# A change to a kernel

A Trainium2 kernel in raw Bass. Each change is traced through the code before it is run; then its result is given, and at the end why.

## The inputs

The reference program's inputs, by name, type and shape:

~~~text
x: float32 [32, 256, 256]
ctx_512: float32 [32, 77, 128]
L0_attn_W_theta: float32 [64, 256]
L0_attn_W_phi: float32 [64, 256]
L0_attn_W_g: float32 [256, 256]
L0_xattn_Wq: float32 [256, 1024]
L0_xattn_Wk: float32 [128, 1024]
L0_xattn_Wv: float32 [128, 1024]
L0_xattn_Wo: float32 [1024, 256]
L0_xattn_bo: float32 [256]
L0_ffn_router_indices: int32 [512, 2]
L0_ffn_routing_weights: float32 [512, 8]
L0_ffn_gate_up_proj: float32 [8, 256, 512]
L0_ffn_gate_up_proj_bias: float32 [8, 512]
L0_ffn_down_proj: float32 [8, 256, 256]
L0_ffn_down_proj_bias: float32 [8, 256]
L1_attn_Wq: float32 [256, 256]
L1_attn_Wk: float32 [256, 256]
L1_attn_Wv: float32 [256, 256]
L1_attn_Wg: float32 [256, 256]
L1_attn_Wgt: float32 [256, 16]
L1_attn_Wo: float32 [256, 256]
L1_xattn_Wq: float32 [256, 256]
L1_xattn_bq: float32 [256]
L1_xattn_Wk: float32 [128, 256]
L1_xattn_bk: float32 [256]
L1_xattn_Wv: float32 [128, 256]
L1_xattn_bv: float32 [256]
L1_ffn_gate_weight: float32 [8, 256]
L1_ffn_ln_gamma: float32 [256]
L1_ffn_ln_beta: float32 [256]
L1_ffn_wi: float32 [8, 256, 1024]
L1_ffn_wo: float32 [8, 1024, 256]
L1_ffn_conf_w1: float32 [128, 256]
L1_ffn_conf_b1: float32 [128]
L1_ffn_conf_w2: float32 [1, 128]
L1_ffn_conf_b2: float32 [1]
L1_ffn_comp_w: float32 [1, 256]
L1_ffn_comp_b: float32 [1]
~~~

## The kernel

This version passes the check below. Parts that the changes do not touch are left out, as marked.

~~~python
from contextlib import ExitStack
import concourse.bass as bass
from concourse import mybir
ALU = mybir.AluOpType
ACT = mybir.ActivationFunctionType
AX = mybir.AxisListType
F32 = mybir.dt.float32
BF16 = mybir.dt.bfloat16
I32 = mybir.dt.int32
P = 128
B, T, D = 32, 256, 256
# ... lines 12 to 20 stand in the diff
        def psum(name, shape):
            return ctx.enter_context(nc.psum_tensor("A_" + name, shape, F32))
        def sem(name):
            return ctx.enter_context(nc.semaphore("A_" + name))
# ... lines 25 to 58 stand in the diff
            def copy_x(p, i, first):
                if not first:
                    pool.wait_ge(uT_done, p - 1)
                for c in range(2):
                    nc.gpsimd.tensor_copy(xn[:, i, c], res[:, p * 2 + c]).then_inc(xn_ready, 1)
            router.numbers(nc).then_inc(numbers, 1)
            for p in range(2):
                pool.wait_ge(x_loaded, 16 * p + 16)
                copy_x(p, p, True)
            with pool.Fori(1, NP // 2) as j:
                for i in range(2):
                    pool.wait_ge(x_loaded, j * 32 + (i + 1) * 16)
# ... lines 71 to 88 stand in the diff
            def transpose_theta(p):
                pe.wait_ge(tp_ready, p + 1)
                for t in range(NT):
# ... lines 92 to 97 stand in the diff
                                                start=t == 0, stop=t == NT - 1)
                last.then_inc(uT_done, 1)
            def transpose_u(p):
                pe.wait_ge(uT_ready, p + 1)
                pe.wait_ge(tT_ready, p + 1)
                for k in range(KD):
                    last = nc.tensor.transpose(ps_ut[:, k * L2:(k + 1) * L2], uT[:, k * P:(k + 1) * P], ident[:])
                last.then_inc(u_done, 1)
            def v_mm(p):
                pe.wait_ge(u_ready, p + 1)
                for k in range(KD):
                    last = nc.tensor.matmul(ps_v[:, 0:D], u[:, k], g_w[:, k], start=k == 0, stop=k == KD - 1)
                last.then_inc(v_done, 1)
            def out_mm(p, i):
                pe.wait_ge(v_ready, p + 1)
                pe.wait_ge(out_added, p)
                for t in range(NT):
                    for c in range(2):
# ... lines 116 to 142 stand in the diff
            v_mm(NP - 1)
# ... lines 144 to 153 stand in the diff
            def copy_uT(p):
                act.wait_ge(uT_done, p + 1)
                nc.scalar.activation(uT[:], ps_uT[:, 0:D], ACT.Copy).then_inc(uT_ready, 1)
            def copy_u(p):
                act.wait_ge(u_done, p + 1)
                nc.scalar.activation(u[:].rearrange("p k l -> p (k l)"), ps_ut[:, 0:KD * L2], ACT.Copy).then_inc(u_ready, 1)
            def copy_v(p):
                act.wait_ge(v_done, p + 1)
# ... lines 162 to 172 stand in the diff
                step(j * 2 + 2, 0)
            copy_theta(NP - 1, 1)
            copy_uT(NP - 1)
            copy_u(NP - 1)
            copy_v(NP - 1)
        @block.vector
        def _(dve):
            def copy_tp(p):
                dve.wait_ge(tp_done, p + 1)
                nc.vector.tensor_copy(tp[:], ps_tp[:]).then_inc(tp_ready, 1)
# ... lines 183 to 196 left out
def cross_attention_weights(nc, ctx, inner):
    shapes = {"wq": [P, KD, inner], "wk": [P, inner], "wv": [P, inner], "wo": [P, inner // P, D], "bo": [P, D]}
    w = {k: ctx.enter_context(nc.sbuf_tensor("B_" + k, shape, F32)) for k, shape in shapes.items()}
    return w, ctx.enter_context(nc.semaphore("B_w_loaded"))
def load_cross_attention_weights(sp, w, w_loaded, i):
    sp.dma_start(w["wq"][:], i["L0_xattn_Wq"].rearrange("(k p) n -> p k n", p=P)).then_inc(w_loaded, 16)
    sp.dma_start(w["wk"][:], i["L0_xattn_Wk"]).then_inc(w_loaded, 16)
    sp.dma_start(w["wv"][:], i["L0_xattn_Wv"]).then_inc(w_loaded, 16)
    sp.dma_start(w["wo"][:], i["L0_xattn_Wo"].rearrange("(k p) n -> p k n", p=P)).then_inc(w_loaded, 16)
    sp.dma_start(w["bo"][:], i["L0_xattn_bo"].rearrange("(a n) -> a n", a=1).partition_broadcast(P)).then_inc(w_loaded, 16)
def cross_attention(nc, res, ident, half, eps, ctxT, ctx_loaded, w, w_loaded):
    H, HD, S = 16, 64, ctxT.shape[2]
    INNER = H * HD
    MT = INNER // P
    Q = 4
    HQ = H // Q
    KB = 3
    G = 32
    U = T // (2 * G)
    GROUPS = [range(0, 3), range(3, 6), range(6, 8)]
    NQ = MT // 2
    with ExitStack() as ctx:
        def sb(name, shape, dt=F32):
            return ctx.enter_context(nc.sbuf_tensor("B_" + name, shape, dt))
        def psum(name, shape):
            return ctx.enter_context(nc.psum_tensor("B_" + name, shape, F32))
        wq, wk, wv, wo, bo = (w[k] for k in ("wq", "wk", "wv", "wo", "bo"))
# ... lines 224 to 227 left out
        xn = sb("xn", [P, NT, D])
        xT = sb("xT", [P, KD, T])
        qT = sb("qT", [P, MT, T])
        ctx_k = sb("ctx_k", [P, 2, S])
        ctx_v = sb("ctx_v", [P, KB * G])
# ... lines 233 to 243 stand in the diff
            return ctx.enter_context(nc.semaphore("B_" + name))
        stats, stats_seen, aggr, var_eps, rstd_ready, xn_ready, resid_ready, ctxk_ready, ctxv_ready, pads_ready, seen = map(
            sem, "stats stats_seen aggr var_eps rstd_ready xn_ready resid_ready ctxk_ready ctxv_ready pads_ready seen".split())
        s_done, av_done, q_done, k_done, v_done, xT_done, w_done = map(
# ... lines 248 to 255 stand in the diff
            def norm_scale(b):
                pool.wait_ge(aggr, b + 1)
                nc.gpsimd.tensor_tensor(veps[:], mv[:, :, 1], eps[:], ALU.add).then_inc(var_eps, 1)
                pool.wait_ge(var_eps, b + 1)
                nc.gpsimd.tensor_tensor(rstd[:], veps[:], half[:], ALU.pow).then_inc(rstd_ready, 1)
            def keep_residual(b):
                pool.wait_ge(xn_ready, b + 1)
# ... lines 263 to 265 left out
            def stage_keys(j, b, first=False):
                if not first:
                    pool.wait_ge(k_done, j * 3)
                    pool.sem_inc(seen)
                nc.gpsimd.tensor_copy(ctx_k[:], ctxT[:, b:b + 2] if first else ctxT[:, bass.ds(b, 2)]).then_inc(ctxk_ready, 1)
            def stage_values(b, first=False):
                if not first:
                    pool.wait_ge(v_done, b * 2)
                    pool.sem_inc(seen)
                nc.gpsimd.tensor_copy(ctx_v[:, 0:S], ctxT[:, b]).then_inc(ctxv_ready, 1)
# ... lines 276 to 280 left out
            nc.gpsimd.memset(prob[:], 0.0).then_inc(pads_ready, 1)
# ... lines 282 to 292 left out
        def _(pe):
            def transpose_x(b, bank):
                pe.wait_ge(xn_ready, b + 1)
                for k in range(KD):
                    for t in range(NT):
                        last = nc.tensor.transpose(ps_m[:, bank, k * T + t * P:k * T + (t + 1) * P],
                                                   xn[:, t, k * P:(k + 1) * P], ident[:])
                last.then_inc(xT_done, 1)
# ... lines 301 to 305 left out
            def project_q(n, bank):
                for i in range(2):
                    m = 2 * n + i
                    for k in range(KD):
                        last = nc.tensor.matmul(ps_m[:, bank, i * T:(i + 1) * T], wq[:, k, m * P:(m + 1) * P], xT[:, k],
                                                start=k == 0, stop=k == KD - 1)
                last.then_inc(q_done, 1)
            def project_v(kb, bank, col, last):
                for q in range(Q):
                    mm = nc.tensor.matmul(ps_m[q * G:(q + 1) * G, bank, col:col + HQ * HD], ctx_v[:, kb * G:(kb + 1) * G],
# ... lines 316 to 330 stand in the diff
                        for q in range(Q):
                            for c in range(2):
                                rows = slice(c * HD, (c + 1) * HD)
                                last = nc.tensor.matmul(ps_s[u % 2][q * G:(q + 1) * G, c, col:col + S],
                                                        qT[rows, r * Q + q, (2 * u + g) * G:(2 * u + g + 1) * G],
                                                        kT[rows, r * Q + q, par], start=True, stop=True)
                last.then_inc(s_done, 1)
            def values(b, par):
                pe.wait_ge(pT_ready, b * U + U)
                pe.wait_ge(v_ready, b * 2 + 2)
                for r in range(2):
                    for kb in range(KB):
                        for q in range(Q):
                            rows = slice(q * G, (q + 1) * G)
                            for c in range(2):
                                last = nc.tensor.matmul(ps_m[c * HD:(c + 1) * HD, q, r * T:(r + 1) * T], v[rows, par, kb, 2 * r + c],
# ... lines 347 to 356 stand in the diff
                if prev:
                    pe.wait_ge(res_ready, b * 2 - 3)
                project_v(0, 0, 0, False)
                project_v(1, 0, HQ * HD, True)
                if prev:
                    pe.wait_ge(res_ready, b * 2 - 2)
                project_v(2, 1, 0, True)
            def project_keys(j):
                pe.wait_ge(ctxk_ready, j + 1)
                project_k(0, 3)
                pe.wait_ge(xT_ready, j * 2 + 1)
# ... lines 368 to 370 left out
            def project_queries(b, keys):
                pe.wait_ge(xT_ready, b + 1)
                for n in range(NQ):
                    if n >= 2:
                        pe.wait_ge(q_ready, b * NQ + (n - 1))
# ... lines 376 to 405 stand in the diff
                project_k(g, g)
            transpose_x(0, 3)
            pe.wait_ge(k_ready, 3)
            pe.wait_ge(xT_ready, 1)
# ... lines 410 to 412 left out
                project_q(n, 2 + n % 2)
            project_values(0, False)
            pe.wait_ge(q_ready, NQ)
# ... lines 416 to 434 stand in the diff
                ms = GROUPS[g]
                act.wait_ge(k_done, j * 3 + (g + 1))
                nc.scalar.activation(kT[:, ms[0]:ms[-1] + 1].rearrange("p m b s -> p (m b s)"), ps_m[:, bank, 0:len(ms) * 2 * S],
                                     ACT.Copy).then_inc(k_ready, 1)
# ... lines 439 to 443 left out
            def copy_x(b, bank):
                act.wait_ge(xT_done, b + 1)
                nc.scalar.activation(xT[:].rearrange("p k t -> p (k t)"), ps_m[:, bank], ACT.Copy).then_inc(xT_ready, 1)
            def copy_v(b, par, bank0, bank1):
                act.wait_ge(v_done, b * 2 + 1)
                nc.scalar.activation(v[:, par, 0:2].rearrange("p a h d -> p (a h d)"), ps_m[:, bank0], ACT.Copy).then_inc(v_ready, 1)
                act.wait_ge(v_done, b * 2 + 2)
                nc.scalar.activation(v[:, par, 2].rearrange("p h d -> p (h d)"), ps_m[:, bank1, 0:HQ * HD], ACT.Copy)\
# ... lines 452 to 471 stand in the diff
                    copy_q(nb)
                    copy_v(nb, 1 - par, 0, 1)
                    exponential(nb, 0)
            for g in range(3):
                copy_k(0, g, g)
            copy_x(0, 3)
# ... lines 478 to 489 left out
        def _(dve):
            def norm_stats(b):
                for t in range(NT):
                    last = nc.vector.bn_stats(st[:, t], res[:, b, t])
                last.then_inc(stats, 1)
                dve.wait_ge(stats, b + 1)
                dve.sem_inc(stats_seen)
                for t in range(NT):
                    last = nc.vector.bn_aggr(mv[:, t], st[:, t])
                last.then_inc(aggr, 1)
            def norm_apply(b):
                dve.wait_ge(rstd_ready, b + 1)
                dve.wait_ge(xT_done, b)
                dve.wait_ge(resid_ready, b)
                for t in range(NT):
                    last = nc.vector.tensor_scalar(xn[:, t], res[:, b, t], mv[:, t, 0:1], rstd[:, t:t + 1],
                                                   ALU.subtract, ALU.mult)
                last.then_inc(xn_ready, 1)
            def shift(b, u):
                sc = ps_s[u % 2][:, :, 0:HQ * S].rearrange("p g (h k) -> p g h k", k=S)
                m = mx[:, u % 2].rearrange("p (g h) -> p g h", g=2)
# ... lines 511 to 520 stand in the diff
                nc.vector.reciprocal(rinv[:, u], rsum[:, u]).then_inc(inv_ready, 1)
                dve.wait_ge(inv_ready, b * U + u + 1)
                nc.vector.tensor_tensor(p, p, rinv[:, u].unsqueeze(2).to_broadcast([P, 2 * HQ, S]), ALU.mult).then_inc(prob_ready, 1)
                dve.wait_ge(prob_ready, b * U + u + 1)
                if not first:
# ... lines 526 to 551 stand in the diff
                    shift(nb, 1)
# ... lines 553 to 567 stand in the diff
def expert_ffn(nc, res, ident, half, idx_d, rw_d, wgu_d, bgu_d, wdn_d, bdn_d, prefetch):
    E, NTOK = wgu_d.shape[0], idx_d.shape[0]
    TI = NTOK // P
    NB = NTOK // T
    with ExitStack() as ctx:
        def sb(name, shape, dt=F32):
            return ctx.enter_context(nc.sbuf_tensor("C_" + name, shape, dt))
        def psum(name, shape):
            return ctx.enter_context(nc.psum_tensor("C_" + name, shape, F32))
# ... lines 577 to 592 left out
        xn = sb("xn", [P, TI, D])
        xT = sb("xT", [P, KD, NTOK])
# ... lines 595 to 600 left out
        def sem(name):
            return ctx.enter_context(nc.semaphore("C_" + name))
        in_loaded, gu_loaded0, gu_loaded1, dn_loaded0, dn_loaded1, step, stats, aggr, var_eps, rstd_ready, xn_ready = map(
            sem, "in_loaded gu_loaded0 gu_loaded1 dn_loaded0 dn_loaded1 step stats aggr var_eps rstd_ready xn_ready".split())
        xT_done, xT_ready, coef_ready, cT_done, cT_ready, bias_done, acc_init = map(
            sem, "xT_done xT_ready coef_ready cT_done cT_ready bias_done acc_init".split())
        h_done, h_read, sig_ready, inter_step, inter_ready, d_done, d_read = map(
            sem, "h_done h_read sig_ready inter_step inter_ready d_done d_read".split())
# ... lines 609 to 769 left out
RET_H, RET_D = 16, 16
RET_U = 4
# ... lines 772 to 782 left out
def retention_weights(nc, ctx):
# ... lines 784 to 786 left out
    return w, ctx.enter_context(nc.semaphore("D_w_loaded"))
# ... lines 788 to 792 left out
def gated_retention(nc, res, ident, half, eps, w, w_loaded, prefetch):
    H, HD, U = RET_H, RET_D, RET_U
    HT = H // 2
    with ExitStack() as ctx:
        def sb(name, shape, dt=F32):
            return ctx.enter_context(nc.sbuf_tensor("D_" + name, shape, dt))
        def psum(name, shape):
            return ctx.enter_context(nc.psum_tensor("D_" + name, shape, F32))
        wqk, wvg, wgt, wo, upto, after, head_mask, block_mask, sel, nsel = (w[k] for k in (
# ... lines 802 to 817 left out
        xn = sb("xn", [P, NT, D])
        xT = sb("xT", [P, KD, T])
# ... lines 820 to 845 left out
        oT = sb("oT", [P, 2, T])
# ... lines 847 to 861 left out
        def sem(name):
            return ctx.enter_context(nc.semaphore("D_" + name))
        set_ready, stats, seen, aggr, var_eps, rstd_ready, xn_ready, resid_ready = map(
            sem, "set_ready stats seen aggr var_eps rstd_ready xn_ready resid_ready".split())
        xT_done, qk_done, vg_done, z_done, bc_done, bcT_done, qkT_done, qdT_done = map(
# ... lines 867 to 869 left out
        xT_ready, qk_raw, vg_raw, ssq_ready, ze_ready, zl_ready, dec_ready, qkT_ready, qdT_ready = map(
            sem, "xT_ready qk_raw vg_raw ssq_ready ze_ready zl_ready dec_ready qkT_ready qdT_ready".split())
        exp_ready, oT_ready, osq_ready, o_ready, eg_ready, yT_ready, norm_step = map(
# ... lines 873 to 875 left out
        y_step, y_ready, sg_ready, res_ready = map(sem, "y_step y_ready sg_ready res_ready".split())
# ... lines 877 to 967 left out
        def _(pe):
            def transpose_x(b):
                pe.wait_ge(xn_ready, b + 1)
                for k in range(KD):
                    for t in range(NT):
                        last = nc.tensor.transpose(ps_f[0][:, k * T + t * P:k * T + (t + 1) * P],
                                                   xn[:, t, k * P:(k + 1) * P], ident[:])
                last.then_inc(xT_done, 1)
            def project(b, t, w, bank, done):
                for k in range(KD):
                    last = nc.tensor.matmul(ps_f[bank][:], xT[:, k, t * P:(t + 1) * P], w[:, k], start=k == 0, stop=k == KD - 1)
                last.then_inc(done, 1)
# ... lines 980 to 1021 left out
            def values(b, n):
# ... lines 1023 to 1155 left out
        def _(act):
            def exponential(b, n):
                act.wait_ge(e_done, b * U + n + 1)
                nc.scalar.activation(dexp[:, n % 2], ps_e[:].rearrange("p a n -> p (a n)"), ACT.Exp).then_inc(exp_ready, 1)
            def copy_x(b):
                act.wait_ge(xT_done, b + 1)
                nc.scalar.activation(xT[:].rearrange("p k t -> p (k t)"), ps_f[0][:], ACT.Copy).then_inc(xT_ready, 1)
# ... lines 1163 to 1262 left out
        def _(dve):
            def norm_stats(b):
                for t in range(NT):
                    last = nc.vector.bn_stats(st[:, t], res[:, b, t])
                last.then_inc(stats, 1)
                dve.wait_ge(stats, b + 1)
                dve.sem_inc(seen)
                for t in range(NT):
                    last = nc.vector.bn_aggr(mv[:, t], st[:, t])
                last.then_inc(aggr, 1)
# ... lines 1273 to 1404 left out
    S = w["bv"].shape[0]
    sp.dma_start(w["bv"][:, 0:D], i["L1_xattn_bv"].rearrange("(a n) -> a n", a=1).partition_broadcast(S)).then_inc(w_loaded, 16)
def cross_attention_and_tokens(nc, res, ident, ones, ctxT, w, w_loaded, logits, tok_scale, gate_bias, gammaT, betaT, gateT, x5_d, fin_late, x5_late, out_late, out):
    S = ctxT.shape[2]
# ... lines 1409 to 1411 left out
    with ExitStack() as ctx:
        def sb(name, shape, dt=F32):
            return ctx.enter_context(nc.sbuf_tensor("E_" + name, shape, dt))
        def psum(name, shape):
            return ctx.enter_context(nc.psum_tensor("E_" + name, shape, F32))
# ... lines 1417 to 1437 left out
        xn = sb("xn", [P, NT, D])
        xT = sb("xT", [P, KD, T])
# ... lines 1440 to 1444 left out
        prob = sb("prob", [P, NT, S])
# ... lines 1446 to 1459 left out
        set_ready, bias_ready, stats, seen, aggr, var_eps, rstd_ready, xn_ready, resid_ready, ctx_ready = map(
            sem, "set_ready bias_ready stats seen aggr var_eps rstd_ready xn_ready resid_ready ctx_ready".split())
        xT_done, k_done, kq_done, v_done, s_done, pT_done, o_done = map(
# ... lines 1463 to 1465 left out
        xT_ready, k_ready, kq_ready, v_ready, max_ready, exp_ready, pT_ready, inv_ready, res_ready = map(
# ... lines 1467 to 1521 left out
            def body(b, att, nxt, nxt2, sums, x5):
                if nxt2:
                    stage_context(b + 2)
                if nxt2 or sums:
                    norm_scale(b + 2, 0 if nxt2 else 1, 2 if sums else 1)
                if sums:
                    x5_scales(b - 1, b + 2, first=not x5)
                if nxt2:
                    keep_residual(b + 2)
# ... lines 1531 to 1542 left out
        def _(pe):
            def transpose_x(b):
                pe.wait_ge(xn_ready, b + 1)
                for k in range(KD):
                    for t in range(NT):
                        last = nc.tensor.transpose(ps_x[:, k, t * P:(t + 1) * P], xn[:, t, k * P:(k + 1) * P], ident[:])
                last.then_inc(xT_done, 1)
# ... lines 1550 to 1560 left out
            def project_v(b):
                pe.wait_ge(v_ready, b)
                nc.tensor.matmul(ps_v[0:S, 0:D + E], ctx_cur[:], wv[:], start=True, stop=True).then_inc(v_done, 1)
            def scores(b):
# ... lines 1565 to 1579 left out
            def values(b):
                pe.wait_ge(pT_ready, b + 1)
                pe.wait_ge(v_ready, b + 1)
                pe.wait_ge(res_ready, b * NT)
                for t in range(NT):
                    last = nc.tensor.matmul(ps_o[:, t, 0:D + E], pT[:, t], v[:], start=True, stop=True)
                last.then_inc(o_done, 1)
# ... lines 1587 to 1621 left out
        def _(act):
            def copy_x(b):
                act.wait_ge(xT_done, b + 1)
                nc.scalar.activation(xT[:], ps_x[:], ACT.Copy).then_inc(xT_ready, 1)
# ... lines 1626 to 1633 left out
            def exponential(b):
                act.wait_ge(max_ready, b + 1)
                for t in range(NT):
                    nc.scalar.activation(prob[:, t], s_out[:, t, 0:S], ACT.Exp, bias=nmx[:, t:t + 1],
                                         accum_out=rsum[:, t:t + 1]).then_inc(exp_ready, 1)
# ... lines 1639 to 1668 left out
        def _(dve):
            def norm_stats(first, last_of):
                for i, b in enumerate((first, last_of)):
                    if b is not None:
                        for t in range(NT):
                            last = nc.vector.bn_stats(st[:, i, t], res[:, b, t])
                last.then_inc(stats, 1)
# ... lines 1676 to 1763 left out
        def sb(name, shape, dt=F32):
            return ctx.enter_context(nc.sbuf_tensor("R_" + name, shape, dt))
# ... lines 1766 to 1787 left out
def route(nc, ones, logits, tok_scale, gate_bias, before, table, capacity, xg, router, prefetch):
# ... lines 1789 to 1792 left out
    with ExitStack() as ctx:
        def sb(name, shape, dt=F32):
            return ctx.enter_context(nc.sbuf_tensor("G_" + name, shape, dt))
        def sem(name):
# ... lines 1797 to 1801 left out
        first = sb("first", [P, NTILE])
# ... lines 1803 to 1806 left out
        prob = sb("prob", [P, NTILE])
# ... lines 1808 to 1918 left out
def moe_ffn(nc, ident, half, gammaT, betaT, table, x5_d, xg, wi, wo, w_in, wi_d, wo_d, out, x5_late, out_late, capacity):
    E, _, I = wi_d.shape
    NTOK = x5_d.shape[0]
# ... lines 1922 to 1924 left out
    with ExitStack() as ctx:
        def sb(name, shape, dt=F32):
            return ctx.enter_context(nc.sbuf_tensor("H_" + name, shape, dt))
        def psum(name, shape):
            return ctx.enter_context(nc.psum_tensor("H_" + name, shape, F32))
        def sem(name):
            return ctx.enter_context(nc.semaphore("H_" + name))
# ... lines 1932 to 1946 left out
        stats, seen, aggr, var_eps, rstd_ready, ng_ready, xT_done, tok_ready, h_done, h_ready, d_done, sum_ready, fin_ready = map(
# ... lines 1948 to 1992 left out
            def body(e, u, more, more2):
                if more:
                    norm_scale(e * 2 + 1, EPS)
                norm_scale(e * 2 + 2 if more else E * 2 - 1, EPS / 4)
                keep_slots(e, u)
                if more2:
                    gather(e + 2, u, None)
                scatter(e)
# ... lines 2001 to 2013 left out
            def transpose(e):
                pe.wait_ge(ng_ready, e + 1)
                for k in range(KD):
                    for t in range(TI):
                        last = nc.tensor.transpose(ps_x[k][:, t * P:(t + 1) * P], ng[:, t, k * P:(k + 1) * P], ident[:])
                last.then_inc(xT_done, 1)
# ... lines 2020 to 2037 left out
            def body(e, u, j, first=False, more=True):
                pe.wait_ge(w_in[u], j * 32 + 32)
                pe.wait_ge(tok_ready, e + 1)
                for m in range(MI):
                    hidden(e, u, m, first)
                down(e, u, first, range(TI // 2))
                if more:
                    transpose(e + 1)
                down(e, u, first, range(TI // 2, TI))
# ... lines 2047 to 2061 left out
            def body(e, more):
                for m in range(MI):
                    act.wait_ge(h_done, e * MI + m + 1)
                    nc.scalar.activation(hT[:, m], ps_h[m % 2][:], ACT.Gelu).then_inc(h_ready, 1)
                if more:
                    tokens(e + 1)
# ... lines 2068 to 2118 left out
def program(nc, i, out):
    with ExitStack() as ctx:
        res = ctx.enter_context(nc.sbuf_tensor("res", [P, B, NT, D], F32))
        ident = ctx.enter_context(nc.sbuf_tensor("ident", [P, P], F32))
# ... lines 2123 to 2125 left out
        NTOK, E = B * T, i["L1_ffn_wi"].shape[0]
        router = RouterNumbers(nc, ctx, NTOK // P, E, CAPACITY)
        ctxT = ctx.enter_context(nc.sbuf_tensor("ctxT", [P, B, i["ctxT"].shape[2]], F32))
        set_ready = ctx.enter_context(nc.semaphore("set_ready"))
        ctx_loaded = ctx.enter_context(nc.semaphore("ctx_loaded"))
        with nc.Block() as block:
            @block.gpsimd
            def _(pool):
# ... lines 2134 to 2137 left out
                nc.gpsimd.affine_select(out=ident[:], in_=ones[:], compare_op=ALU.is_equal, fill=0.0, base=0,
                                        pattern=[[-1, P]], channel_multiplier=1)
        with ExitStack() as cross:
            w, w_loaded = cross_attention_weights(nc, cross, i["L0_xattn_Wk"].shape[1])
# ... lines 2142 to 2148 stand in the diff
        gammaT = ctx.enter_context(nc.sbuf_tensor("gammaT", [P, KD], F32))
        betaT = ctx.enter_context(nc.sbuf_tensor("betaT", [P, KD], F32))
        fin_late = ctx.enter_context(nc.sbuf_tensor("fin_late", [P, 4, NT, D], F32))
        x5_late, out_late = (ctx.enter_context(nc.semaphore(name)) for name in ("x5_late", "out_late"))
# ... lines 2153 to 2178 left out
        I = wi_d.shape[2]
        xg = ctx.enter_context(nc.sbuf_tensor("xg", [P, 2, CAPACITY // P, D], F32))
        wi = ctx.enter_context(nc.sbuf_tensor("wi", [P, 2, KD, I], F32))
        wo = ctx.enter_context(nc.sbuf_tensor("wo", [P, 2, I // P, D], F32))
# ... lines 2183 to 2187 left out
        moe_ffn(nc, ident, half, gammaT, betaT, table, x5_d, xg, wi, wo, w_in, wi_d, wo_d, out, x5_late, out_late, CAPACITY)
CAPACITY = 512
def kernel(**inputs):
    import ml_dtypes
    import numpy as np
    import concourse.bacc as bacc
# ... lines 2194 to 2203 stand in the diff
    arrays["L0_ffn_gate_up"] = np.concatenate([w[..., ::2], w[..., 1::2]], -1)
    arrays["L0_ffn_gate_up_bias"] = np.concatenate([bias[:, ::2], bias[:, 1::2]], -1).reshape(len(bias), -1, P).transpose(2, 0, 1)
    for k in ("L1_xattn_bq", "L1_xattn_Wk", "L1_xattn_bk", "L1_xattn_Wv", "L1_xattn_bv", "L1_ffn_ln_gamma", "L1_ffn_ln_beta",
              "L1_ffn_wi", "L1_ffn_wo"):
        arrays[k] = given[k]
    arrays["L1_xattn_WvT"] = given["L1_xattn_Wv"].T
# ... lines 2210 to 2224 left out
    arrays = {k: np.ascontiguousarray(a) for k, a in arrays.items()}
# ... lines 2226 to 2230 left out
~~~

## The check

Each version is built for the chip and then run in the instruction-level simulator with its race detector on. The run must end, and the outputs must be finite and agree with the reference within bounds. A version can fail by a data race, a semaphore race, a deadlock, NaN or inf, wrong values, a read of memory that it has not written, or a refusal by the build. The simulator fills memory that was never written with NaN and refuses most reads of bytes that still belong to an earlier tile.

## Change 1, to the kernel above

~~~diff
--- before.py
+++ after.py
@@ -12,9 +12,10 @@
 NT = T // P
 KD = D // P
 LATENT = 64
-def linear_attention(nc, res, ident, x_in, wthT, wphT, wgT, prefetch, router):
+def linear_attention(nc, res, ident, x_in, xT_in, tp_in, wgT, prefetch, router):
     L2 = 2 * LATENT
     NP = B // 2
+    XB = 4
     with ExitStack() as ctx:
         def sb(name, shape, dt=F32):
             return ctx.enter_context(nc.sbuf_tensor("A_" + name, shape, dt))
@@ -25,34 +26,41 @@
         tp_w = sb("tp_w", [P, KD, L2])
         g_w = sb("g_w", [P, KD, D])
         xn = sb("xn", [P, 2, 2, NT, D])
-        xT = sb("xT", [P, 2, KD, T])
+        xT = sb("xT", [P, XB, 2, KD, T])
         tp = sb("tp", [P, NT, 2, 2, LATENT])
         thetaT = sb("thetaT", [L2, 2, T])
         uT = sb("uT", [L2, D])
         u = sb("u", [P, KD, L2])
         v = sb("v", [L2, D])
-        ps_xT = psum("ps_xT", [P, 2, KD, T])
         ps_tp = psum("ps_tp", [P, NT, 2, 2, LATENT])
         ps_uT = psum("ps_uT", [L2, 512])
         ps_ut = psum("ps_ut", [P, 512])
         ps_v = psum("ps_v", [L2, 512])
         ps_out = psum("ps_out", [P, 2, NT, D])
-        weights, x_loaded, xn_ready, xT_done, xT_ready, tp_done, tp_ready = map(
-            sem, "weights x_loaded xn_ready xT_done xT_ready tp_done tp_ready".split())
+        tp_loaded, g_loaded, x_loaded, xT_loaded0, xT_loaded1, xn_ready, tp_done, tp_ready = map(
+            sem, "tp_loaded g_loaded x_loaded xT_loaded0 xT_loaded1 xn_ready tp_done tp_ready".split())
+        xT_loaded = (xT_loaded0, xT_loaded1)
         tT_done, tT_ready, uT_done, uT_ready, u_done, u_ready, v_done, v_ready, out_done, out_added = map(
             sem, "tT_done tT_ready uT_done uT_ready u_done u_ready v_done v_ready out_done out_added".split())
         numbers = sem("numbers")
         block = ctx.enter_context(nc.Block())
         @block.sync
         def _(sp):
-            sp.dma_start(tp_w[:, :, 0:LATENT], wthT.rearrange("(k p) l -> p k l", p=P)).then_inc(weights, 16)
-            sp.dma_start(tp_w[:, :, LATENT:L2], wphT.rearrange("(k p) l -> p k l", p=P)).then_inc(weights, 16)
-            for c in range(NP):
-                if c:
-                    sp.wait_ge(x_loaded, 16 * c)
-                sp.dma_start(res[:, 2 * c:2 * c + 2], x_in[2 * c:2 * c + 2].rearrange("b (t p) d -> p b t d", p=P)).then_inc(x_loaded, 16)
-                if c == 0:
-                    sp.dma_start(g_w[:], wgT.rearrange("(k p) l -> p k l", p=P)).then_inc(weights, 16)
+            def load_xT(p):
+                sp.dma_start(xT[:, p % XB], xT_in[p]).then_inc(xT_loaded[p % 2], 16)
+            sp.dma_start(tp_w[:], tp_in).then_inc(tp_loaded, 16)
+            load_xT(0)
+            sp.dma_start(res[:, 0:2], x_in[:, 0:2]).then_inc(x_loaded, 16)
+            load_xT(1)
+            sp.dma_start(g_w[:], wgT.rearrange("(k p) l -> p k l", p=P)).then_inc(g_loaded, 16)
+            for p in range(1, NP):
+                sp.wait_ge(x_loaded, 16 * p)
+                sp.dma_start(res[:, 2 * p:2 * p + 2], x_in[:, 2 * p:2 * p + 2]).then_inc(x_loaded, 16)
+                if p + 1 < NP:
+                    sp.wait_ge(xT_loaded[(p + 1) % 2], 16 * ((p + 1) // 2))
+                    if p + 1 >= XB:
+                        sp.wait_ge(tp_done, p + 2 - XB)
+                    load_xT(p + 1)
             prefetch(sp)
         @block.gpsimd
         def _(pool):
@@ -71,18 +79,12 @@
                     copy_x(j * 2 + i, i, False)
         @block.tensor
         def _(pe):
-            def transpose_x(p, i):
-                for c in range(2):
-                    pe.wait_ge(xn_ready, p * 2 + (c + 1))
+            def project(p, slot, c, turn):
+                if c == 0:
+                    pe.wait_ge(xT_loaded[slot % 2], turn)
+                for t in range(NT):
                     for k in range(KD):
-                        for t in range(NT):
-                            last = nc.tensor.transpose(ps_xT[:, c, k, t * P:(t + 1) * P], xn[:, i, c, t, k * P:(k + 1) * P], ident[:])
-                    last.then_inc(xT_done, 1)
-            def project(p, c):
-                pe.wait_ge(xT_ready, p * 2 + (c + 1))
-                for t in range(NT):
-                    for k in range(KD):
-                        last = nc.tensor.matmul(ps_tp[:, t, :, c], xT[:, c, k, t * P:(t + 1) * P],
+                        last = nc.tensor.matmul(ps_tp[:, t, :, c], xT[:, slot, c, k, t * P:(t + 1) * P],
                                                 tp_w[:, k].rearrange("p (s l) -> p s l", s=2), start=k == 0, stop=k == KD - 1)
                 if c == 1:
                     last.then_inc(tp_done, 1)
@@ -92,6 +94,7 @@
                     last = nc.tensor.transpose(ps_ut[:, D + t * P:D + (t + 1) * P], tp[:, t, 0].rearrange("p c l -> p (c l)"), ident[:])
                 last.then_inc(tT_done, 1)
             def uT_mm(p, i):
+                pe.wait_ge(xn_ready, p * 2 + 2)
                 for t in range(NT):
                     for c in range(2):
                         last = nc.tensor.matmul(ps_uT[c * LATENT:(c + 1) * LATENT, 0:D], tp[:, t, 1, c], xn[:, i, c, t],
@@ -116,27 +119,36 @@
                         rows = slice(c * LATENT, (c + 1) * LATENT)
                         last = nc.tensor.matmul(ps_out[:, c, t], thetaT[rows, i, t * P:(t + 1) * P], v[rows], start=True, stop=True)
                 last.then_inc(out_done, 1)
-            def step(p, i, first=False):
-                transpose_x(p + 1, 1 - i)
+            def step(p, slot, turn, first=False):
+                i = slot % 2
                 uT_mm(p, i)
-                if not first:
+                if first:
+                    pe.wait_ge(tp_ready, p + 1)
+                else:
                     out_mm(p - 1, 1 - i)
-                project(p + 1, 0)
+                project(p + 1, (slot + 1) % XB, 0, turn)
                 transpose_u(p)
-                project(p + 1, 1)
+                project(p + 1, (slot + 1) % XB, 1, turn)
+                if first:
+                    pe.wait_ge(g_loaded, 16)
                 v_mm(p)
                 transpose_theta(p + 1)
-            pe.wait_ge(weights, 48)
-            transpose_x(0, 0)
-            project(0, 0)
-            project(0, 1)
+            pe.wait_ge(tp_loaded, 16)
+            project(0, 0, 0, 16)
+            project(0, 0, 1, 16)
             transpose_theta(0)
-            step(0, 0, first=True)
-            step(1, 1)
-            with pe.Fori(1, NP // 2 - 1) as j:
-                step(j * 2, 0)
-                step(j * 2 + 1, 1)
-            step(NP - 2, 0)
+            step(0, 0, 16, first=True)
+            step(1, 1, 32)
+            step(2, 2, 32)
+            step(3, 3, 48)
+            with pe.Fori(1, NP // XB - 1) as j:
+                step(j * 4, 0, j * 32 + 16)
+                step(j * 4 + 1, 1, j * 32 + 32)
+                step(j * 4 + 2, 2, j * 32 + 32)
+                step(j * 4 + 3, 3, j * 32 + 48)
+            step(NP - 4, 0, NP * 8 - 16)
+            step(NP - 3, 1, NP * 8)
+            step(NP - 2, 2, NP * 8)
             uT_mm(NP - 1, 1)
             out_mm(NP - 2, 0)
             transpose_u(NP - 1)
@@ -144,10 +156,6 @@
             out_mm(NP - 1, 1)
         @block.scalar
         def _(act):
-            def copy_x(p):
-                for c in range(2):
-                    act.wait_ge(xT_done, p * 2 + (c + 1))
-                    nc.scalar.activation(xT[:, c], ps_xT[:, c], ACT.Copy).then_inc(xT_ready, 1)
             def copy_theta(p, i):
                 act.wait_ge(tT_done, p + 1)
                 nc.scalar.activation(thetaT[:, i], ps_ut[:, D:D + T], ACT.Copy).then_inc(tT_ready, 1)
@@ -162,11 +170,9 @@
                 nc.scalar.activation(v[:], ps_v[:, 0:D], ACT.Copy, scale=D ** -0.5).then_inc(v_ready, 1)
             def step(p, i):
                 copy_theta(p, i)
-                copy_x(p + 1)
                 copy_uT(p)
                 copy_u(p)
                 copy_v(p)
-            copy_x(0)
             step(0, 0)
             with act.Fori(0, NP // 2 - 1) as j:
                 step(j * 2 + 1, 1)
@@ -233,11 +239,11 @@
         kT = sb("kT", [P, MT, 2, S])
         v = sb("v", [P, 2, KB, HQ, HD])
         mx = sb("mx", [P, 2, 2 * HQ])
-        prob = sb("prob", [P, 2, 2, HQ, KB * G])
+        prob = sb("prob", [P, U, 2, HQ, KB * G])
         rsum = sb("rsum", [P, U, 2 * HQ])
         rinv = sb("rinv", [P, U, 2 * HQ])
         pT = sb("pT", [P, KB, 2, 2 * U, 2, G])
-        oT = sb("oT", [P, MT, T])
+        oT = sb("oT", [P, Q, 2, T])
         ps_s = [psum(f"ps_s{i}", [P, 2, 512]) for i in range(2)]
         ps_m = psum("ps_m", [P, 4, 512])
         def sem(name):
@@ -248,8 +254,8 @@
             sem, "s_done av_done q_done k_done v_done xT_done w_done".split())
         exp_ready, pT_ready, oT_ready, q_ready, k_ready, v_ready, xT_ready = map(
             sem, "exp_ready pT_ready oT_ready q_ready k_ready v_ready xT_ready".split())
-        max_ready, sub_ready, sum_ready, inv_ready, prob_ready, res_ready, pe_seen = map(
-            sem, "max_ready sub_ready sum_ready inv_ready prob_ready res_ready pe_seen".split())
+        max_ready, sub_ready, sum_ready, inv_ready, prob_ready, res_ready = map(
+            sem, "max_ready sub_ready sum_ready inv_ready prob_ready res_ready".split())
         block = ctx.enter_context(nc.Block())
         @block.gpsimd
         def _(pool):
@@ -316,15 +322,7 @@
                                           wv[:].rearrange("p (r q n) -> p q r n", r=2, q=Q)[:, q], start=True, stop=True)
                 if last:
                     mm.then_inc(v_done, 1)
-            def project_values(b, bank0, bank1, free0, free1):
-                pe.wait_ge(ctxv_ready, b + 1)
-                free0()
-                project_v(0, bank0, 0, False)
-                project_v(1, bank0, HQ * HD, True)
-                free1()
-                project_v(2, bank1, 0, True)
             def scores(u, par):
-                pe.sem_inc(pe_seen)
                 for g in range(2):
                     for r in range(2):
                         col = (2 * g + r) * S
@@ -347,10 +345,12 @@
                                                         pT[rows, kb, c, :, r], start=kb == 0, stop=kb == KB - 1)
                 last.then_inc(av_done, 1)
             def project_out(b, t, bank):
-                pe.wait_ge(oT_ready, b * 2 + 2)
-                for m in range(MT):
-                    last = nc.tensor.matmul(ps_m[:, bank, 0:D], oT[:, m, t * P:(t + 1) * P], wo[:, m],
-                                            start=m == 0, stop=m == MT - 1)
+                for q in range(Q):
+                    if t == 0 and q % 2 == 0:
+                        pe.wait_ge(oT_ready, b * 2 + 1 + q // 2)
+                    for r in range(2):
+                        last = nc.tensor.matmul(ps_m[:, bank, 0:D], oT[:, q, r, t * P:(t + 1) * P], wo[:, r * Q + q],
+                                                start=q + r == 0, stop=q + r == Q)
                 last.then_inc(w_done, 1)
             def project_values(b, prev):
                 pe.wait_ge(ctxv_ready, b + 1)
@@ -376,30 +376,33 @@
                     elif keys is not None:
                         pe.wait_ge(k_ready, keys * 3 + 2 + n)
                     project_q(n, 2 + n % 2)
-            def body(b, par, prev=True, keys=None, more=True):
-                nb = b + 1
+            def body(b):
+                nb, prev, more = b + 1, b > 0, b + 1 < B
+                keys = nb // 2 if more and nb % 2 == 0 else None
                 pe.wait_ge(sub_ready, b * U + 1)
-                scores(2, par)
+                scores(2, b % 2)
                 pe.wait_ge(sub_ready, b * U + 2)
-                scores(3, par)
+                scores(3, b % 2)
                 if prev:
                     project_out(b - 1, 0, 0)
+                if more:
+                    transpose_x(nb, 2)
+                if prev:
                     project_out(b - 1, 1, 1)
                 if more:
-                    transpose_x(nb, 2)
                     if keys is not None:
                         project_keys(keys)
                     project_queries(nb, keys)
                     project_values(nb, prev)
                     pe.wait_ge(sub_ready, b * U + 3)
                     pe.wait_ge(q_ready, nb * NQ + NQ)
-                    scores(0, 1 - par)
+                    scores(0, nb % 2)
                     pe.wait_ge(sub_ready, b * U + 4)
-                    scores(1, 1 - par)
+                    scores(1, nb % 2)
                     pe.wait_ge(v_ready, nb * 2 + 2)
                 else:
                     pe.wait_ge(res_ready, b * 2)
-                values(b, par)
+                values(b, b % 2)
             pe.wait_ge(w_loaded, 80)
             pe.wait_ge(ctxk_ready, 1)
             for g in range(3):
@@ -416,19 +419,14 @@
             scores(0, 0)
             scores(1, 0)
             pe.wait_ge(v_ready, 2)
-            body(0, 0, prev=False)
-            body(1, 1, keys=1)
-            with pe.Fori(1, B // 2 - 1) as j:
-                body(j * 2, 0)
-                body(j * 2 + 1, 1, keys=j + 1)
-            body(B - 2, 0)
-            body(B - 1, 1, more=False)
+            for b in range(B):
+                body(b)
             project_out(B - 1, 0, 0)
             project_out(B - 1, 1, 1)
         @block.scalar
         def _(act):
             def exponential(b, u):
-                p = prob[:, u % 2].rearrange("p g h k -> p (g h) k")[:, :, 0:S]
+                p = prob[:, u].rearrange("p g h k -> p (g h) k")[:, :, 0:S]
                 act.wait_ge(sub_ready, b * U + u + 1)
                 nc.scalar.activation(p, p, ACT.Exp, scale=HD ** -0.5).then_inc(exp_ready, 1)
             def copy_k(j, g, bank):
@@ -452,20 +450,21 @@
                     .then_inc(v_ready, 1)
             def copy_oT(b):
                 act.wait_ge(av_done, b + 1)
-                for r in range(2):
-                    nc.scalar.activation(oT[:, 4 * r:4 * r + 4], ps_m[:, :, r * T:(r + 1) * T], ACT.Copy).then_inc(oT_ready, 1)
+                for i in range(2):
+                    banks = slice(2 * i, 2 * i + 2)
+                    nc.scalar.activation(oT[:, banks], ps_m[:, banks].rearrange("p q (r t) -> p q r t", r=2), ACT.Copy)\
+                        .then_inc(oT_ready, 1)
             def body(b, par, prev=True, keys=None, more=True):
                 nb = b + 1
                 if prev:
                     copy_oT(b - 1)
                 exponential(b, 1)
                 exponential(b, 2)
+                exponential(b, 3)
                 if more:
                     copy_x(nb, 2)
                 if keys is not None:
                     copy_k(keys, 0, 3)
-                exponential(b, 3)
-                if keys is not None:
                     copy_k(keys, 1, 2)
                     copy_k(keys, 2, 3)
                 if more:
@@ -511,10 +510,10 @@
                 dve.wait_ge(s_done, b * U + u + 1)
                 nc.vector.tensor_reduce(m, sc, AX.X, ALU.max).then_inc(max_ready, 1)
                 dve.wait_ge(max_ready, b * U + u + 1)
-                nc.vector.tensor_tensor(prob[:, u % 2, :, :, 0:S], sc, m.unsqueeze(3).to_broadcast([P, 2, HQ, S]),
+                nc.vector.tensor_tensor(prob[:, u, :, :, 0:S], sc, m.unsqueeze(3).to_broadcast([P, 2, HQ, S]),
                                         ALU.subtract).then_inc(sub_ready, 1)
             def normalise(b, u, first=False):
-                p = prob[:, u % 2].rearrange("p g h k -> p (g h) k")[:, :, 0:S]
+                p = prob[:, u].rearrange("p g h k -> p (g h) k")[:, :, 0:S]
                 dve.wait_ge(exp_ready, b * U + u + 1)
                 nc.vector.tensor_reduce(rsum[:, u], p, AX.X, ALU.add).then_inc(sum_ready, 1)
                 dve.wait_ge(sum_ready, b * U + u + 1)
@@ -526,26 +525,26 @@
                     dve.wait_ge(av_done, b)
                 for c in range(2):
                     last = nc.vector.transpose(pT[:, :, c, 2 * u:2 * u + 2].rearrange("p a g r j -> p (g r) a j"),
-                                               prob[:, u % 2, c].rearrange("p h (a j) -> p h a j", j=G))
+                                               prob[:, u, c].rearrange("p h (a j) -> p h a j", j=G))
                 last.then_inc(pT_ready, 1)
             def add_out(b, t):
                 dve.wait_ge(w_done, b * 2 + t + 1)
                 nc.vector.tensor_tensor(res[:, b, t], res[:, b, t], ps_m[:, t, 0:D], ALU.add).then_inc(res_ready, 1)
-            def body(b, first=False, more=True):
+            def body(b, first=False, more=True, stats=True):
                 nb = b + 1
-                if more:
-                    norm_stats(nb)
-                normalise(b, 0, first)
-                normalise(b, 1, first)
                 if more:
                     norm_apply(nb)
                 shift(b, 2)
                 shift(b, 3)
+                normalise(b, 0, first)
+                normalise(b, 1, first)
                 normalise(b, 2, first)
                 if not first:
                     dve.wait_ge(resid_ready, b)
                     add_out(b - 1, 0)
                     add_out(b - 1, 1)
+                if stats:
+                    norm_stats(nb + 1)
                 normalise(b, 3, first)
                 if more:
                     shift(nb, 0)
@@ -553,15 +552,14 @@
             dve.wait_ge(pads_ready, 2)
             norm_stats(0)
             norm_apply(0)
+            norm_stats(1)
             shift(0, 0)
             shift(0, 1)
             body(0, first=True)
-            body(1)
-            with dve.Fori(1, B // 2 - 1) as j:
-                body(j * 2)
-                body(j * 2 + 1)
-            body(B - 2)
-            body(B - 1, more=False)
+            with dve.Fori(1, B - 2) as b:
+                body(b)
+            body(B - 2, stats=False)
+            body(B - 1, more=False, stats=False)
             dve.wait_ge(resid_ready, B)
             for t in range(NT):
                 add_out(B - 1, t)
@@ -2142,7 +2140,7 @@
             def prefetch_cross(sp):
                 sp.dma_start(ctxT[:], i["ctxT"].rearrange("b p s -> p b s")).then_inc(ctx_loaded, 16)
                 load_cross_attention_weights(sp, w, w_loaded, i)
-            linear_attention(nc, res, ident, i["x"], i["L0_attn_W_thetaT"], i["L0_attn_W_phiT"], i["L0_attn_W_gT"], prefetch_cross, router)
+            linear_attention(nc, res, ident, i["x"], i["xT"], i["L0_attn_tp"], i["L0_attn_W_gT"], prefetch_cross, router)
             cross_attention(nc, res, ident, half, eps, ctxT, ctx_loaded, w, w_loaded)
         before = ctx.enter_context(nc.sbuf_tensor("before", [P, P], F32))
         gateT = ctx.enter_context(nc.sbuf_tensor("gateT", [P, KD, E], F32))
@@ -2194,10 +2192,13 @@
     from concourse.bass_utils import run_bass_kernel_spmd
     nc = bacc.Bacc("TRN2", target_bir_lowering=False, num_devices=1)
     given = {k: np.asarray(v) for k, v in inputs.items()}
-    arrays = {k: given[k] for k in ("x", "L0_xattn_Wq", "L0_xattn_Wk", "L0_xattn_Wv", "L0_xattn_Wo", "L0_xattn_bo")}
+    arrays = {k: given[k] for k in ("L0_xattn_Wq", "L0_xattn_Wk", "L0_xattn_Wv", "L0_xattn_Wo", "L0_xattn_bo")}
     arrays["ctxT"] = given["ctx_512"].transpose(0, 2, 1)
-    for k in ("L0_attn_W_theta", "L0_attn_W_phi", "L0_attn_W_g"):
-        arrays[k + "T"] = given[k].T
+    arrays["x"] = given["x"].reshape(B, NT, P, D).transpose(2, 0, 1, 3)
+    arrays["xT"] = given["x"].reshape(B // 2, 2, T, KD, P).transpose(0, 4, 1, 3, 2)
+    tp = np.concatenate([given["L0_attn_W_theta"], given["L0_attn_W_phi"]], 0)
+    arrays["L0_attn_tp"] = tp.T.reshape(KD, P, 2 * LATENT).transpose(1, 0, 2)
+    arrays["L0_attn_W_gT"] = given["L0_attn_W_g"].T
     for k in ("L0_ffn_router_indices", "L0_ffn_routing_weights", "L0_ffn_down_proj", "L0_ffn_down_proj_bias"):
         arrays[k] = given[k]
     w, bias = given["L0_ffn_gate_up_proj"], given["L0_ffn_gate_up_proj_bias"]
~~~

### Trace

1. Hunks in order.
- `linear_attention`: takes `xT_in`, `tp_in`. `xT` becomes `[P, XB, 2, KD, T]` with XB = 4, `ps_xT` goes, and `weights`, `xT_done`, `xT_ready` give way to `tp_loaded`, `g_loaded`, `xT_loaded0/1`.
- SP: loads `xT` slots and `res` pairs.
- PE: `transpose_x` goes, `project` reads a slot, `uT_mm` gains a `xn_ready` wait, the loop is by fours.
- ACT: `copy_x` of this block goes.
- `cross_attention` buffers: `prob` gets U slots, `oT` becomes `[P, Q, 2, T]`, `pe_seen` goes.
- PE there: the shadowed `project_values` goes, `project_out` has new order and waits, `transpose_x` moves between the two `project_out` calls, and the body is unrolled over b.
- ACT there: `copy_oT` by bank pairs, `exponential(b, 3)` earlier.
- DVE there: reordered body, statistics one batch earlier, Fori over single b.
- Host: new layouts of `x`, `xT`, `L0_attn_tp`.

2. Host layouts. `reshape(B // 2, 2, T, KD, P).transpose(0, 4, 1, 3, 2)` gives [16, P, 2, KD, T], so `xT_in[p]` is [P, 2, KD, T], the shape of `xT[:, p % XB]`. The feature index is k*128+p, as the former transposes made it. `x` becomes [P, B, NT, D] with token t*128+p, matching the old rearrange. `tp` is theta over phi, [128, 256], and becomes [P, KD, 128] with theta in columns 0:64. The old two loads put the same values there. Declaration of the arrays lies in omitted lines.

3. SP slot reuse. Load 4 is issued at p = 3 into slot 0, after `wait_ge(tp_done, 1)`, and `tp_done` 1 comes from the last matmul of `project(0)`. Load 15 at p = 14 waits for tp_done 12, i.e. project(11), the last reader of slot 3. The Trainium skill's tensor-engine page says MATMULs complete in program order, so the last one's increment covers the rest.
Can two loads in flight share a semaphore? Load 2 waits xT_loaded0 ≥ 16, load 3 waits xT_loaded1 ≥ 16, load 15 waits xT_loaded1 ≥ 112, which is its seven predecessors. Each semaphore has one load in flight. This respects the DMA page's warning about a shared semaphore. `x_loaded` is serialized by `wait_ge(x_loaded, 16 * p)`.

4. PE turns. Batch pair n needs 16*(n//2+1).
- step(0): n=1, 16. step(1): n=2, 32. step(2): n=3, 32. step(3): n=4, 48. All match.
- j = 2: n=9 needs 80 and gets 80; n=10 and 11 need 96 and get 96; n=12 needs 112 and gets 112.
- Fori(1, 3) covers steps 4 to 11; the tail gives n=13 → 112, n=14 → 128, n=15 → 128. All match, and slots 1, 2, 3 are right.

5. Does losing `xn_ready` in front of the transposes leave anything open? `uT_mm(p)` waits `p * 2 + 2`, both copies of pair p. Pool refills the slot only after `uT_done` p-1, the matmul of p-2. The DVE addition into `res` follows out_mm(p), itself after uT_mm(p), so Pool has read `res` first.
`ident` is now first read by `transpose_theta(0)`, whose printed waits do not lead back to Pool in this block. It was written in an earlier `nc.Block()`. Buffer reuse between A_ and B_ already depends on a block ending all engines' work, so this leans on that same boundary; its barrier is not printed.

6. PSUM in A. `project(p+1, 0)` overwrites `ps_tp`: PE waited `tp_ready` p+1 in `transpose_theta(p)`. `tp` is rewritten after tp_done p+2, which follows uT_mm(p) on PE. `transpose_u` waits tT_ready, so ACT is out of the shared `ps_ut` bank; transpose_theta(p+1) follows `v_mm`'s wait on u_ready. `g_w` is first read in v_mm(0), behind `g_loaded`. `tp_w` is behind `tp_loaded`.
The DVE loop of this block is omitted, but PE still issues out_mm(p-1) before project(p+1).

7. Space. `xT` grows 4 to 16 KiB while `res` is 64 KiB and cross weights are 25 KiB. `prob` grows 6 to 12 KiB in the next block. The visible sum is far below 208 KiB; `RouterNumbers` is unprinted. PSUM shrinks by two banks in A.

8. `project_out`. Old m = 4r+q; now `oT[:, q, r]` meets `wo[:, r * Q + q]`. `start=q + r == 0` holds only at (0,0), `stop=q + r == Q` only at (3,1). At b = 5, project_out(4,0) waits oT_ready 9 (banks 0,1 copied) then 10 before q = 2. It writes bank 0 while ACT may still read banks 2 and 3, which are different banks. project_out(4,1) writes bank 1, also copied. `oT` is overwritten after av_done of values(5), later on PE.

9. Is bank 2 free for the moved `transpose_x(nb, 2)`? For b > 0, project_out(b-1,0) waited for both oT copies. For b = 0, `pe.wait_ge(q_ready, NQ)` closed the last use. Project_k(1,2), project_k(2,3) and the queries keep their waits: `xT_ready`, `k_ready`, `q_ready`.

10. PE parity: b=1 gives keys 1, b=3 gives keys 2, b=31 has more False and keys None. `b % 2` equals the former par. The removed `pe_seen` has no printed wait.

11. DVE statistics. Before the body: stats 0, apply 0, stats 1. body(0) does apply 1, stats 2; body(29) does apply 30, stats 31; body(30) does apply 31 with none after. All 32 are covered. Does stats b+2 overwrite `mv` under Pool's norm_scale(b+1)? norm_apply(b+1) waited `rstd_ready` b+2, so Pool has read it. `rstd` is rewritten only after aggr b+3, behind norm_apply(b+1) on DVE. `res[:, b+2]` reaches at most 31, and keep_residual touches a different batch.

12. `prob` slots. shift(b,2) writes slot 2 after normalise(b-1,2) on the same engine. shift(nb,0) comes after normalise(b,0). ps_s[0] is rewritten by scores(2) after sub_ready 4b+1. Pads of all four slots come from `memset(prob[:], 0.0)`.

13. Deadlock at b = 5. norm_apply(6) needs rstd 7 (aggr 7 issued in body(4)), xT_done 6 and resid_ready 6, from batch 5's earlier work. Shifts 2 and 3 need scores 2 and 3, needing sub_ready 21 and 22, already given. ACT runs copy_oT(4), exps 1 to 3, copy_x(6). values(4) needs pT_ready 20, given by normalise(4,3), before shift(5,0). normalise(5,0) waits av_done 5, satisfied by values(4). add_out(4) needs project_out(4), needing copy_oT(4) and, through transpose_x(6,2), norm_apply(6), which is earlier on DVE. Then PE projects, and shift(6,0) follows scores. At b = 31, `res_ready` 62 is met before values. Pool's order is omitted; its needs shown are all from earlier bodies. No cycle appears.

14. Weighing. No fault was found. The riskiest new access is the early write of bank 0 by `project_out` during `copy_oT`, closed by `pe.wait_ge(oT_ready, b * 2 + 1 + q // 2)`; next is xT slot reuse, closed by `sp.wait_ge(tp_done, p + 2 - XB)`. What remains is unseen Pool and DVE order. The forecast is a pass.

Verdict before the run: it passes the check (chance of passing: 84 in 100).

### Result

The version passed the check. It also gave the right result on a Trainium2 chip.

## Why change 1 passed

A near version failed with a data race:

~~~text
RaceCondition: Single-core race (core 0)
WRITE(B_prob) without proper synchronization with prior op WRITE(B_prob) which is Activation instruction #75, but this WRITE is only synchronized with Activation instructions through #74.
Prior Instruction I-8795 : ACT Activation wait:S[B_sub_ready]>=1 out=[dt.float32@B_prob_set:[[1536, 128], [96, 8], [1, 77]]] in=[dt.float32@B_prob_set:[[1536, 128], [96, 8], [1, 77]], 0, 0.125, 0] func=ActivationFunctionType.Exp  update:S[B_exp_ready]++1
[cut]
~~~

From that version to this one (the hunks that bear on the fault; 2 others are left out):

~~~diff
--- before.py
+++ after.py
@@ -240,9 +240,9 @@
         v = sb("v", [P, 2, KB, HQ, HD])
         mx = sb("mx", [P, 2, 2 * HQ])
-        prob = sb("prob", [P, 2, 2, HQ, KB * G])
+        prob = sb("prob", [P, U, 2, HQ, KB * G])
         rsum = sb("rsum", [P, U, 2 * HQ])
         rinv = sb("rinv", [P, U, 2 * HQ])
         pT = sb("pT", [P, KB, 2, 2 * U, 2, G])
-        oT = sb("oT", [P, MT, T])
+        oT = sb("oT", [P, Q, 2, T])
         ps_s = [psum(f"ps_s{i}", [P, 2, 512]) for i in range(2)]
         ps_m = psum("ps_m", [P, 4, 512])
@@ -426,5 +427,5 @@
         def _(act):
             def exponential(b, u):
-                p = prob[:, u % 2].rearrange("p g h k -> p (g h) k")[:, :, 0:S]
+                p = prob[:, u].rearrange("p g h k -> p (g h) k")[:, :, 0:S]
                 act.wait_ge(sub_ready, b * U + u + 1)
                 nc.scalar.activation(p, p, ACT.Exp, scale=HD ** -0.5).then_inc(exp_ready, 1)
@@ -508,8 +511,8 @@
                 nc.vector.tensor_reduce(m, sc, AX.X, ALU.max).then_inc(max_ready, 1)
                 dve.wait_ge(max_ready, b * U + u + 1)
-                nc.vector.tensor_tensor(prob[:, u % 2, :, :, 0:S], sc, m.unsqueeze(3).to_broadcast([P, 2, HQ, S]),
+                nc.vector.tensor_tensor(prob[:, u, :, :, 0:S], sc, m.unsqueeze(3).to_broadcast([P, 2, HQ, S]),
                                         ALU.subtract).then_inc(sub_ready, 1)
             def normalise(b, u, first=False):
-                p = prob[:, u % 2].rearrange("p g h k -> p (g h) k")[:, :, 0:S]
+                p = prob[:, u].rearrange("p g h k -> p (g h) k")[:, :, 0:S]
                 dve.wait_ge(exp_ready, b * U + u + 1)
                 nc.vector.tensor_reduce(rsum[:, u], p, AX.X, ALU.add).then_inc(sum_ready, 1)
@@ -523,5 +526,5 @@
                 for c in range(2):
                     last = nc.vector.transpose(pT[:, :, c, 2 * u:2 * u + 2].rearrange("p a g r j -> p (g r) a j"),
-                                               prob[:, u % 2, c].rearrange("p h (a j) -> p h a j", j=G))
+                                               prob[:, u, c].rearrange("p h (a j) -> p h a j", j=G))
                 last.then_inc(pT_ready, 1)
             def add_out(b, t):
~~~

The easiest place to break is the DVE body, where `shift(b, 2)` and `shift(b, 3)` now run before `normalise(b, 0)`. In the earlier kernel, with slots indexed `u % 2`, `normalise(b, 0)` came first. Its `dve.wait_ge(exp_ready, b * U + u + 1)` held the write of slot 0 until ACT's in-place Exp had finished.

The near version has the early shifts but only two slots. The message names the ACT Exp that waits `S[B_sub_ready]>=1`, which is batch 0, u = 0. Its row step of 1536 floats is two slots of 768. The unnamed second write is likely the `tensor_tensor` of `shift(0, 2)`, since 2 % 2 = 0: DVE waits only for `s_done` and its own `max_ready`, neither of which covers that Exp.

Here `prob = sb("prob", [P, U, 2, HQ, KB * G])` gives four slots, and shift, Exp, normalise and transpose all index `u`. The previous Exp on slot 2 is that of batch b-1, and `normalise(b - 1, 2)` waited for its `exp_ready` earlier on DVE. For b = 0 there is no earlier Exp. The rule is the checker's, in the message: a write must be synchronized with the other engine's earlier write of those bytes.

The trace in hindsight. The forecast was right. Step 12 decides it: "shift(b,2) writes slot 2 after normalise(b-1,2) on the same engine". It holds, but it leaves out that `normalise` carries the `exp_ready` wait that orders ACT's write, and it does not say that the moved shifts made two slots too few. Step 14 ranked other accesses as riskiest.

Step 5 rested on an unprinted block boundary for `ident`; steps 6, 11 and 13 leaned on left-out DVE or Pool lines. The pass settles those doubts for the checker, and the chip run gave the right result. Step 7's space total, left incomplete, is settled by the build.

To carry over. When a producer is moved ahead of the consumer whose wait also protected a rotating slot, recount the slots and find, for each rewrite, the wait that covers the other engine's last write of that slot.
